# A change to a kernel

A Trainium2 kernel in raw Bass. Each change is traced through the code before it is run; then its result is given, and at the end why.

## The inputs

From the reference program:

~~~python
kernel_name = 'mk_dlrm_tower_d1_rec_r8_2fca9b'
~~~

The reference program's inputs, by name, type and shape:

~~~text
dense_ctx: float32 [512, 16]
ids: int32 [512, 32]
tbl_0: float32 [12500, 256]
tbl_1: float32 [1000, 256]
tbl_2: float32 [1000, 256]
tbl_3: float32 [1250, 256]
tbl_4: float32 [12500, 256]
tbl_5: float32 [12500, 256]
tbl_6: float32 [12500, 256]
tbl_7: float32 [1000, 256]
tbl_8: float32 [12500, 256]
tbl_9: float32 [1000, 256]
tbl_10: float32 [1250, 256]
tbl_11: float32 [1250, 256]
tbl_12: float32 [1000, 256]
tbl_13: float32 [1250, 256]
tbl_14: float32 [1000, 256]
tbl_15: float32 [1000, 256]
tbl_16: float32 [12500, 256]
tbl_17: float32 [1250, 256]
tbl_18: float32 [12500, 256]
tbl_19: float32 [1250, 256]
tbl_20: float32 [12500, 256]
tbl_21: float32 [1250, 256]
tbl_22: float32 [1250, 256]
tbl_23: float32 [1000, 256]
tbl_24: float32 [1000, 256]
tbl_25: float32 [1250, 256]
tbl_26: float32 [1250, 256]
tbl_27: float32 [1250, 256]
tbl_28: float32 [1250, 256]
tbl_29: float32 [1250, 256]
tbl_30: float32 [1000, 256]
tbl_31: float32 [1000, 256]
W_top1: float32 [512, 512]
b_top1: float32 [512]
W_top2: float32 [512, 256]
b_top2: float32 [256]
W_top3: float32 [256, 1]
~~~

## The kernel

This version passes the check below.

~~~python
from contextlib import ExitStack
import concourse.bass as bass
from concourse import mybir
F32 = mybir.dt.float32
I32 = mybir.dt.int32
U8 = mybir.dt.uint8
ALU = mybir.AluOpType
ACT = mybir.ActivationFunctionType
P = 128
FIELDS = 32
QUADS = P // FIELDS
BATCH = 512
DIM = 256
CHUNKS = DIM // P
GROUPS = BATCH // QUADS
SLOTS = FIELDS // QUADS
H1 = 512
H2 = 256
N1 = H1 // P
N2 = H2 // P
DENSE = 16
ROW_BYTES = DIM * 4
BLOCK = 128
BLOCKS = BATCH // BLOCK
BLOCK_GROUPS = BLOCK // QUADS
HOT = 4
COLD = FIELDS - HOT
HOT_CHUNKS = 8
HOT_BATCH = BATCH - BLOCK
UNITS = HOT * (BLOCKS - 1)
UNIT_STEPS = HOT_CHUNKS * CHUNKS
MASKS = 3
OWN = QUADS * COLD
BLOCK_FETCHES = (BLOCK_GROUPS,) + (BLOCK_GROUPS - HOT,) * (BLOCKS - 1)
FIRST_FETCH = tuple(sum(BLOCK_FETCHES[:b]) for b in range(BLOCKS))
FETCHES = sum(BLOCK_FETCHES)
PAIRS = FETCHES // 2
RING = 24
PARTS = ((0, 14), (14, 24), (24, 32))
SINGLE = (43, 83, 109)
SP_ROWS = 320
ACT_ROWS = P * len(SINGLE) - SP_ROWS
ACT_ROW_PAIRS = range(10, 42)
LOAD = 32
GATHERED = tuple(n for n in range(FETCHES) if n not in SINGLE)
IDLE_AT = {46: 8, 51: 8, 53: 8, 55: 8, 56: 8}
IDLE_PASSES = 17
def block_of(fetch):
    return max(b for b in range(BLOCKS) if fetch >= FIRST_FETCH[b])
def group_of(fetch):
    b = block_of(fetch)
    return BLOCK_GROUPS * b + fetch - FIRST_FETCH[b]
def groups_by(pair):
    fetch = 2 * pair + 2
    return group_of(fetch) if fetch < FETCHES else GROUPS
def last_pair(b):
    return (FIRST_FETCH[b] + BLOCK_FETCHES[b]) // 2 - 1
def dots_by_pair():
    at = {}
    for b in range(BLOCKS):
        for n, (_, end) in enumerate(PARTS):
            if (b, n) >= (BLOCKS - 1, len(PARTS) - 2):
                continue
            first = next(pair for pair in range(PAIRS) if groups_by(pair) >= BLOCK_GROUPS * b + end) + 2
            pieces = ((0, 4), (4, 8)) if n == len(PARTS) - 1 else ((0, 2), (2, 4), (4, 6), (6, 8))
            for i, piece in enumerate(pieces):
                at.setdefault(first + i, []).append((len(PARTS) * b + n, piece))
    return at
DOTS_AT = dots_by_pair()
BLOCK_READY = {b: last_pair(b) + 4 for b in range(BLOCKS - 1)}
def mlp_stages():
    at = {}
    for b, ready in BLOCK_READY.items():
        if b < BLOCKS - 2:
            for n in range(2 * N1):
                at.setdefault(ready + n, []).append(("h1", b, n // 2, n % 2, 2))
            for m in range(N2):
                at.setdefault(ready + 2 * N1 + 1 + m, []).append(("h2", b, m))
            at.setdefault(ready + 2 * N1 + 4, []).append(("y", b))
        else:
            for m in range(N1):
                at.setdefault(ready + m, []).append(("h1", b, m, 0, 1))
            for m in range(N2):
                at.setdefault(ready + N1 + 1, []).append(("h2", b, m))
            at.setdefault(ready + N1 + 3, []).append(("y", b))
    return at
MLP_AT = mlp_stages()
def lookups_by_pair():
    at = {}
    pair = 1
    for unit in range(UNITS):
        first = 0
        for steps in (5, 5, 6) if unit in (0, 1, 2, 3, 8, 11) else (4, 4, 4, 4):
            at[pair] = (unit, first, first + steps)
            first += steps
            pair += 1
    return at
LOOKUP_AT = lookups_by_pair()
UNIT_END = {unit: pair for pair, (unit, _, end) in LOOKUP_AT.items() if end == UNIT_STEPS}
UNIT_START = {unit: pair for pair, (unit, first, _) in LOOKUP_AT.items() if first == 0}
LOAD_AT = {1: ("table", 1, 0), 2: ("table", 1, 1), 4: ("table", 2, 0), 5: ("table", 2, 1), 6: ("ids", 1),
           7: ("table", 3, 0), 8: ("table", 3, 1), 9: ("ids", 2),
           **{10 + n: ("w1", n) for n in range(SLOTS)}, 18: ("w2",)}
def tower_kernel(nc, ids, single_ids, hot_ids, hot_tables, tables, dense, w1, w2, vectors, y):
    hot_rows = hot_tables.shape[1] // HOT_CHUNKS
    with ExitStack() as ctx:
        def sb(name, shape, dt=F32):
            return ctx.enter_context(nc.sbuf_tensor(name, shape, dt))
        def psum(name, shape):
            return ctx.enter_context(nc.psum_tensor(name, shape, F32))
        def sem(name):
            return ctx.enter_context(nc.semaphore(name))
        ids_sb = sb("ids_sb", [P, 2, FETCHES], I32)
        idx = sb("idx", [P, FETCHES], I32)
        ident = sb("ident", [P, P])
        rows = sb("rows", [P, RING, DIM])
        single_sb = sb("single_sb", [1, 2, SP_ROWS + ACT_ROWS], I32)
        row_at = sb("row_at", [1, SP_ROWS + ACT_ROWS], I32)
        single_rows = sb("single_rows", [P, len(SINGLE), DIM])
        hot_ids_sb = sb("hot_ids_sb", [P, BLOCKS - 1, HOT, BLOCK], I32)
        hot_number_i = sb("hot_number_i", [P, HOT_CHUNKS], I32)
        hot_number = sb("hot_number", [P, HOT_CHUNKS])
        hot_sb = sb("hot_sb", [P, HOT, HOT_CHUNKS, DIM])
        mask = sb("mask", [P, MASKS, HOT_CHUNKS, BLOCK])
        hot_xt = sb("hot_xt", [P, CHUNKS, HOT_BATCH, HOT])
        xt = sb("xt", [P, 2, CHUNKS, 2, QUADS, FIELDS])
        last_xt = sb("last_xt", [P, BLOCKS - 1, CHUNKS, HOT, QUADS, FIELDS])
        z = sb("z", [P, SLOTS, BATCH])
        w1_sb = sb("w1_sb", [P, SLOTS, H1])
        w2_sb = sb("w2_sb", [P, N1, H2])
        vec_sb = sb("vec_sb", [P, N1 + 2 * N2])
        h1 = sb("h1", [P, N1, BLOCK])
        h2 = sb("h2", [P, N2, BLOCK])
        y_row = sb("y_row", [1, BATCH])
        single_u8 = single_rows[:].bitcast(U8)
        tables_u8 = tables.rearrange("r d -> (r d)").bitcast(U8)
        b1 = vec_sb[:, 0:N1]
        b2 = vec_sb[:, N1:N1 + N2]
        w3 = vec_sb[:, N1 + N2:N1 + 2 * N2]
        xt_ps = psum("xt_ps", [P, 2, CHUNKS, 2, P])
        gram_ps = psum("gram_ps", [P, 3, 16, FIELDS])
        hot_ps = psum("hot_ps", [P, 4, BLOCK])
        act_ps = psum("act_ps", [P, 4, BLOCK])
        dve_ps = psum("dve_ps", [P, 4, BLOCK])
        h1_ps = [act_ps[:, 0, :], dve_ps[:, 0, :], act_ps[:, 1, :], dve_ps[:, 1, :]]
        h2_ps = [act_ps[:, 2, :], dve_ps[:, 2, :]]
        y_ps = dve_ps[0:1, 3, :]
        ids_loaded = sem("ids_loaded")
        single_loaded = sem("single_loaded")
        hot_ids_loaded = [sem(f"hot_ids_loaded_{n}") for n in range(BLOCKS - 1)]
        hot_loaded = [[sem(f"hot_loaded_{l}_{n}") for n in range(2)] for l in range(HOT)]
        dense_loaded = sem("dense_loaded")
        w1_loaded = sem("w1_loaded")
        w2_loaded = sem("w2_loaded")
        vec_loaded = sem("vec_loaded")
        idx_ready = sem("idx_ready")
        row_summed = sem("row_summed")
        row_at_ready = sem("row_at_ready")
        ident_zeroed = sem("ident_zeroed")
        ident_ready = sem("ident_ready")
        numbered = sem("numbered")
        number_ready = sem("number_ready")
        mask_ready = sem("mask_ready")
        looked_up = sem("looked_up")
        hot_copied = sem("hot_copied")
        rows_landed = [sem(f"rows_landed_{n}") for n in range(RING)]
        single_landed = [sem(f"single_landed_{n}") for n in range(len(SINGLE))]
        transposed = sem("transposed")
        xt_ready = sem("xt_ready")
        xt_last_dve = sem("xt_last_dve")
        xt_last_act = sem("xt_last_act")
        hot_placed = sem("hot_placed")
        hot_placed_last = sem("hot_placed_last")
        gram_done = sem("gram_done")
        z_dve = sem("z_dve")
        z_act = sem("z_act")
        h1_done = sem("h1_done")
        h1_act = sem("h1_act")
        h1_dve = sem("h1_dve")
        h2_done = sem("h2_done")
        h2_act = sem("h2_act")
        h2_dve = sem("h2_dve")
        y_done = sem("y_done")
        y_copied = sem("y_copied")
        y_stored = sem("y_stored")
        z_by_quad = z[:].rearrange("p s (g q) -> p q g s", q=QUADS)
        def first_group(part):
            return BLOCK_GROUPS * (part // len(PARTS)) + PARTS[part % len(PARTS)][0]
        def end_group(part):
            return BLOCK_GROUPS * (part // len(PARTS)) + PARTS[part % len(PARTS)][1]
        def copy_dots(copy, quads, part, piece):
            first, end = first_group(part), end_group(part)
            for q, jq in [(q, jq) for q in quads for jq in range(QUADS)][piece[0]:piece[1]]:
                lo = 1 if jq == 0 else 0
                last = copy(
                    z_by_quad[FIELDS * jq:FIELDS * (jq + 1), q, first:end, lo:SLOTS],
                    gram_ps[FIELDS * q:FIELDS * (q + 1), part % 3, 0:end - first, SLOTS * jq + lo:SLOTS * (jq + 1)])
            return last
        def copy_own(copy, pair, places):
            bank = pair % 2
            if block_of(2 * pair) == 0:
                return copy(xt[:, bank, :, places].rearrange("p k l q f -> p (k l q f)"),
                            xt_ps[:, bank, :, places].rearrange("p k l r -> p (k l r)"))
            return copy(xt[:, bank, :, places].rearrange("p k l q f -> p (k l) q f")[:, :, :, 0:COLD],
                        xt_ps[:, bank, :, places, 0:OWN].rearrange("p k l (q f) -> p (k l) q f", q=QUADS))
        def copy_shared(copy, fetch, ps, chunks, count):
            b = block_of(fetch)
            field = fetch - FIRST_FETCH[b]
            to = last_xt[:, b - 1, chunks].rearrange("p k g q f -> p k (g q) f")
            return copy(to[:, :, :, field:field + count].rearrange("p k s f -> p k f s"), ps)
        def place_hot(copy, pair):
            s = QUADS * group_of(2 * pair) - BLOCK
            return copy(xt[:, pair % 2].rearrange("p k l q f -> p k (l q) f")[:, :, :, COLD:FIELDS],
                        hot_xt[:, :, s:s + 2 * QUADS, :])
        def place_hot_last(copy, b):
            s = BLOCK * b - QUADS * HOT
            return copy(last_xt[:, b - 1].rearrange("p k g q f -> p k (g q) f")[:, :, :, COLD:FIELDS],
                        hot_xt[:, :, s:s + QUADS * HOT, :])
        def fetch_rows(engine, kind, lo, hi):
            _, starts = nc.values_load_multi_w_load_instructions(
                row_at[:, lo:hi], engines=[kind], min_val=0, max_val=(tables.shape[0] - 1) * ROW_BYTES,
                skip_runtime_bounds_check_because="each DMA checks its own address against the table's end")
            for n, start in enumerate(starts):
                at, p = divmod(lo + n, P)
                yield engine.dma_start(single_u8[p:p + 1, at, :], tables_u8[bass.ds(start, ROW_BYTES)]
                                       ).then_inc(single_landed[at], 16)
        block = ctx.enter_context(nc.Block())
        @block.sync
        def _(sp):
            sp.dma_start(ids_sb[:], ids).then_inc(ids_loaded, 16)
            sp.dma_start(single_sb[:], single_ids).then_inc(single_loaded, 16)
            sp.wait_ge(row_at_ready, 1)
            for lo in range(0, SP_ROWS, LOAD):
                for _ in fetch_rows(sp, mybir.EngineType.SP, lo, min(lo + LOAD, SP_ROWS)):
                    pass
            sp.wait_ge(y_copied, BLOCKS)
            sp.dma_start(y.rearrange("b o -> o b"), y_row[:]).then_inc(y_stored, 16)
            sp.wait_ge(y_stored, 16)
        @block.gpsimd
        def _(pool):
            nc.gpsimd.iota(hot_number_i[:], pattern=[[1, HOT_CHUNKS]], base=0,
                           channel_multiplier=HOT_CHUNKS).then_inc(numbered, 1)
            nc.gpsimd.memset(ident[:], 0.0).then_inc(ident_zeroed, 1)
            pool.wait_ge(ident_zeroed, 1)
            nc.gpsimd.affine_select(out=ident[:], in_=ident[:], compare_op=ALU.not_equal, fill=1.0,
                                    base=0, pattern=[[-1, P]], channel_multiplier=1).then_inc(ident_ready, 1)
            pool.wait_ge(idx_ready, 1)
            for n, fetch in enumerate(GATHERED):
                if n == RING:
                    pool.wait_ge(idx_ready, 2)
                if n >= RING:
                    pool.wait_ge(transposed, GATHERED[n - RING] + 1)
                pool.indirect_dma_start(rows[:, n % RING, :], None, tables,
                                        bass.IndirectOffsetOnAxis(idx[:, fetch:fetch + 1], 0)
                                        ).then_inc(rows_landed[n % RING], 16)
        @block.tensor
        def _(pe):
            def fetched(fetch):
                if fetch in SINGLE:
                    n = SINGLE.index(fetch)
                    pe.wait_ge(single_landed[n], 16 * P)
                    return single_rows[:, n, :]
                n = GATHERED.index(fetch)
                pe.wait_ge(rows_landed[n % RING], 16 * (n // RING + 1))
                return rows[:, n % RING, :]
            def transpose_fetch(fetch):
                x = fetched(fetch)
                for k in range(CHUNKS):
                    last = nc.tensor.transpose(xt_ps[:, fetch // 2 % 2, k, fetch % 2, :], x[:, P * k:P * (k + 1)],
                                               ident[:])
                last.then_inc(transposed, 1)
            def gram_group(g, group_xt):
                b, at = divmod(g, BLOCK_GROUPS)
                n = max(n for n in range(len(PARTS)) if at >= PARTS[n][0])
                part = len(PARTS) * b + n
                if at == PARTS[n][0] and part >= 3:
                    pe.wait_ge(z_dve, part - 2)
                    pe.wait_ge(z_act, part - 2)
                for k in range(CHUNKS):
                    for q in range(QUADS):
                        x = group_xt[:, k, q, :]
                        last = nc.tensor.matmul(gram_ps[FIELDS * q:FIELDS * (q + 1), part % 3, at - PARTS[n][0], :],
                                                x, x, start=(k == 0), stop=(k == CHUNKS - 1))
                last.then_inc(gram_done, 1)
            def gram_fetch(fetch):
                gram_group(group_of(fetch), xt[:, fetch // 2 % 2, :, fetch % 2])
            def gram_last(b):
                pe.wait_ge(hot_placed_last, b)
                for n in range(HOT):
                    gram_group(BLOCK_GROUPS * (b + 1) - HOT + n, last_xt[:, b - 1, :, n])
            def wait_placed(pair):
                if block_of(2 * pair) > 0:
                    pe.wait_ge(hot_placed, pair - last_pair(0))
            def gram_pair(pair):
                pe.wait_ge(xt_ready, pair + 1)
                wait_placed(pair)
                for place in range(2):
                    gram_fetch(2 * pair + place)
                b = block_of(2 * pair)
                if b and pair == last_pair(b):
                    gram_last(b)
            def look_up(unit, first, end):
                l, b = unit % HOT, unit // HOT
                for step in range(first, end):
                    k, c = divmod(step, HOT_CHUNKS)
                    if step == 0:
                        pe.wait_ge(mask_ready, unit + 1)
                        if unit:
                            pe.wait_ge(hot_copied, unit)
                    if b == 0 and k == 0 and c % (HOT_CHUNKS // 2) == 0:
                        pe.wait_ge(hot_loaded[l][2 * c // HOT_CHUNKS], 16)
                    last = nc.tensor.matmul(hot_ps[:, k, :], hot_sb[0:hot_rows, l, c, P * k:P * (k + 1)],
                                            mask[0:hot_rows, unit % MASKS, c, :],
                                            start=(c == 0), stop=(c == HOT_CHUNKS - 1))
                if end == UNIT_STEPS:
                    last.then_inc(looked_up, 1)
            def idle(passes):
                for _ in range(passes):
                    nc.tensor.transpose(hot_ps[:, 0, :], ident[:], ident[:])
            def h1_part(b, m, n, count):
                if n == 0:
                    if m == 0 and b:
                        pe.wait_ge(h2_act, b)
                    elif m == 1 and b:
                        pe.wait_ge(y_copied, b)
                    elif m >= 2:
                        pe.wait_ge(h1_dve if m % 2 else h1_act, 2 * b + 1)
                if n == 0 and m == 0:
                    parts = len(PARTS) * (b + 1)
                    pe.wait_ge(z_dve, parts)
                    pe.wait_ge(z_act, parts)
                    if b == 0:
                        pe.wait_ge(dense_loaded, 16)
                        pe.wait_ge(w1_loaded, 16 * SLOTS)
                for s in range(SLOTS // count * n, SLOTS // count * (n + 1)):
                    last = nc.tensor.matmul(h1_ps[m], w1_sb[:, s, P * m:P * (m + 1)],
                                            z[:, s, BLOCK * b:BLOCK * (b + 1)],
                                            start=(s == 0), stop=(s == SLOTS - 1))
                if n == count - 1:
                    last.then_inc(h1_done, 1)
            def h2_part(b, m):
                if b == 0:
                    pe.wait_ge(w2_loaded, 16)
                pe.wait_ge(h1_act, 2 * b + 2)
                for k in range(N1):
                    if m == 0 and k == N1 - 1:
                        pe.wait_ge(h1_dve, 2 * b + 2)
                    last = nc.tensor.matmul(h2_ps[m], w2_sb[:, k, P * m:P * (m + 1)],
                                            h1[:, k, :], start=(k == 0), stop=(k == N1 - 1))
                last.then_inc(h2_done, 1)
            def y_all(b):
                if b == 0:
                    pe.wait_ge(vec_loaded, 16)
                pe.wait_ge(h2_dve, b + 1)
                for m in reversed(range(N2)):
                    if m == 0:
                        pe.wait_ge(h2_act, b + 1)
                    last = nc.tensor.matmul(y_ps, w3[:, m:m + 1], h2[:, m, :],
                                            start=(m == N2 - 1), stop=(m == 0))
                last.then_inc(y_done, 1)
            def mlp_at(pair):
                for kind, *what in MLP_AT.get(pair, ()):
                    if kind == "h1":
                        h1_part(*what)
                    elif kind == "h2":
                        h2_part(*what)
                    else:
                        y_all(*what)
            pe.wait_ge(ident_ready, 1)
            for place in range(2):
                transpose_fetch(place)
            for pair in range(1, PAIRS - 1):
                for place in range(2):
                    transpose_fetch(2 * pair + place)
                gram_pair(pair - 1)
                if pair in LOOKUP_AT:
                    look_up(*LOOKUP_AT[pair])
                mlp_at(pair)
                if pair in IDLE_AT:
                    if pair == min(IDLE_AT):
                        pe.wait_ge(hot_copied, UNITS)
                    idle(IDLE_AT[pair])
            gram_pair(PAIRS - 2)
            transpose_fetch(FETCHES - 2)
            pe.wait_ge(xt_ready, PAIRS)
            wait_placed(PAIRS - 1)
            gram_fetch(FETCHES - 2)
            x = fetched(FETCHES - 1)
            for k in range(CHUNKS):
                last = nc.tensor.transpose(xt_ps[:, k, 0, 0, :], x[:, P * k:P * (k + 1)], ident[:])
            last.then_inc(transposed, 1)
            pe.wait_ge(xt_last_dve, 1)
            pe.wait_ge(xt_last_act, 1)
            gram_fetch(FETCHES - 1)
            gram_last(BLOCKS - 1)
            idle(IDLE_PASSES)
            b = BLOCKS - 1
            for m in range(N1):
                h1_part(b, m, 0, 1)
            for m in range(N2):
                h2_part(b, m)
            y_all(b)
        def last_own(copy, k):
            return copy(xt[:, (PAIRS - 1) % 2, k, 1, :, 0:COLD],
                        xt_ps[:, k, 0, 0, 0:OWN].rearrange("p (q f) -> p q f", q=QUADS))
        def last_shared(copy, k):
            return copy_shared(copy, FETCHES - 1, xt_ps[:, k, 0:1, 0:1, OWN:P], slice(k, k + 1), 1)
        @block.vector
        def _(dve):
            dve.wait_ge(ids_loaded, 16)
            for lo, hi in ((0, RING + 1), (RING + 1, FETCHES)):
                nc.vector.tensor_tensor(idx[:, lo:hi], ids_sb[:, 0, lo:hi], ids_sb[:, 1, lo:hi],
                                        ALU.add).then_inc(idx_ready, 1)
            dve.wait_ge(single_loaded, 16)
            nc.vector.tensor_tensor(row_at[:], single_sb[:, 0, :], single_sb[:, 1, :],
                                    ALU.add).then_inc(row_summed, 1)
            dve.wait_ge(row_summed, 1)
            nc.vector.tensor_scalar(row_at[:], row_at[:], ROW_BYTES, None, ALU.mult).then_inc(row_at_ready, 1)
            dve.wait_ge(numbered, 1)
            nc.vector.tensor_copy(hot_number[:], hot_number_i[:]).then_inc(number_ready, 1)
            def make_mask(unit):
                l, b = unit % HOT, unit // HOT
                if unit == 0:
                    dve.wait_ge(number_ready, 1)
                if l == 0:
                    dve.wait_ge(hot_ids_loaded[b], 16)
                if unit >= MASKS:
                    dve.wait_ge(looked_up, unit - MASKS + 1)
                for c in range(HOT_CHUNKS):
                    last = nc.vector.tensor_scalar(mask[0:hot_rows, unit % MASKS, c, :],
                                                   hot_ids_sb[0:hot_rows, b, l, :],
                                                   hot_number[0:hot_rows, c:c + 1], None, ALU.is_equal)
                last.then_inc(mask_ready, 1)
            def copy_pair(pair):
                dve.wait_ge(transposed, 2 * pair + 2)
                if block_of(2 * pair):
                    copy_shared(nc.vector.tensor_copy, 2 * pair, xt_ps[:, pair % 2, :, :, OWN:P],
                                slice(0, CHUNKS), 2)
                copy_own(nc.vector.tensor_copy, pair, slice(0, 2)).then_inc(xt_ready, 1)
            def dots(part, piece):
                dve.wait_ge(gram_done, end_group(part))
                last = copy_dots(nc.vector.tensor_copy, (0, 1), part, piece)
                if piece[1] == 8:
                    last.then_inc(z_dve, 1)
            def h1_relu(b, m):
                dve.wait_ge(h1_done, N1 * b + m + 1)
                nc.vector.tensor_scalar(h1[:, m, :], h1_ps[m], b1[:, m:m + 1], 0.0,
                                        ALU.add, ALU.max).then_inc(h1_dve, 1)
            def h2_relu(b):
                dve.wait_ge(h2_done, N2 * b + 2)
                nc.vector.tensor_scalar(h2[:, 1, :], h2_ps[1], b2[:, 1:2], 0.0,
                                        ALU.add, ALU.max).then_inc(h2_dve, 1)
            def y_copy(b):
                dve.wait_ge(y_done, b + 1)
                nc.vector.tensor_copy(y_row[:, BLOCK * b:BLOCK * (b + 1)], y_ps).then_inc(y_copied, 1)
            def mlp_behind(pair):
                for kind, b, *what in MLP_AT.get(pair - 1, ()):
                    if kind == "h1" and what[0] % 2 and what[1] == what[2] - 1:
                        h1_relu(b, what[0])
                    elif kind == "h2" and what[0] == 1:
                        h2_relu(b)
                    elif kind == "y":
                        y_copy(b)
            for pair in range(PAIRS - 1):
                copy_pair(pair)
                if pair == 2:
                    dve.wait_ge(vec_loaded, 16)
                if pair == 0:
                    make_mask(0)
                    make_mask(1)
                for unit in range(2, UNITS):
                    if pair == UNIT_START[unit] - 2:
                        make_mask(unit)
                for part, piece in DOTS_AT.get(pair, ()):
                    dots(part, piece)
                mlp_behind(pair)
            part = len(PARTS) * BLOCKS - 1
            dots(part - 1, (0, 4))
            dve.wait_ge(transposed, FETCHES - 1)
            copy_shared(nc.vector.tensor_copy, FETCHES - 2, xt_ps[:, (PAIRS - 1) % 2, :, 0:1, OWN:P],
                        slice(0, CHUNKS), 1)
            copy_own(nc.vector.tensor_copy, PAIRS - 1, slice(0, 1)).then_inc(xt_ready, 1)
            dots(part - 1, (4, 8))
            dve.wait_ge(transposed, FETCHES)
            last_own(nc.vector.tensor_copy, 0)
            last_shared(nc.vector.tensor_copy, 0).then_inc(xt_last_dve, 1)
            dots(part, (0, 8))
            b = BLOCKS - 1
            h1_relu(b, 1)
            h1_relu(b, 3)
            h2_relu(b)
            y_copy(b)
        @block.scalar
        def _(act):
            hot_by_row = hot_tables.rearrange("l (p c) d -> l p c d", c=HOT_CHUNKS)
            def load_table(l, n):
                half = slice(n * HOT_CHUNKS // 2, (n + 1) * HOT_CHUNKS // 2)
                act.dma_start(hot_sb[0:hot_rows, l, half, :], hot_by_row[l, :, half, :]).then_inc(hot_loaded[l][n], 16)
            def load_ids(b):
                act.dma_start(hot_ids_sb[0:hot_rows, b].rearrange("p l n -> p (l n)"),
                              hot_ids[b:b + 1, :].to_broadcast([hot_rows, HOT * BLOCK])
                              ).then_inc(hot_ids_loaded[b], 16)
            act.wait_ge(ids_loaded, 16)
            load_ids(0)
            load_table(0, 0)
            load_table(0, 1)
            act.dma_start(vec_sb[:], vectors).then_inc(vec_loaded, 16)
            act.dma_start(z[0:FIELDS, 0, :], dense).then_inc(dense_loaded, 16)
            def load_at(pair):
                if pair in LOAD_AT:
                    kind, *what = LOAD_AT[pair]
                    act.wait_ge(transposed, 2 * pair)
                    if kind == "table":
                        load_table(*what)
                    elif kind == "ids":
                        load_ids(*what)
                    elif kind == "w1":
                        act.dma_start(w1_sb[:, what[0], :], w1[:, what[0], :]).then_inc(w1_loaded, 16)
                    else:
                        act.dma_start(w2_sb[:], w2.rearrange("(k p) n -> p k n", p=P)).then_inc(w2_loaded, 16)
            def all_rows():
                for lo in range(SP_ROWS, SP_ROWS + ACT_ROWS, LOAD):
                    yield from fetch_rows(act, mybir.EngineType.Activation, lo,
                                          min(lo + LOAD, SP_ROWS + ACT_ROWS))
            rows_left = all_rows()
            def some_rows(pair):
                if pair in ACT_ROW_PAIRS:
                    if pair == ACT_ROW_PAIRS[0]:
                        act.wait_ge(row_at_ready, 1)
                    for _ in range(ACT_ROWS // len(ACT_ROW_PAIRS)):
                        next(rows_left)
            def copy_looked_up(unit):
                l, b = unit % HOT, unit // HOT
                act.wait_ge(looked_up, unit + 1)
                nc.scalar.copy(hot_xt[:, :, BLOCK * b:BLOCK * (b + 1), l], hot_ps[:, 0:CHUNKS, :]
                               ).then_inc(hot_copied, 1)
            def place(pair):
                if block_of(2 * pair):
                    act.wait_ge(hot_copied, HOT * block_of(2 * pair))
                    act.wait_ge(gram_done, groups_by(pair - 2))
                    place_hot(nc.scalar.copy, pair).then_inc(hot_placed, 1)
                    b = block_of(2 * pair)
                    if 2 * pair == FIRST_FETCH[b]:
                        place_hot_last(nc.scalar.copy, b).then_inc(hot_placed_last, 1)
            def dots(part, piece):
                act.wait_ge(gram_done, end_group(part))
                last = copy_dots(nc.scalar.copy, (2, 3), part, piece)
                if piece[1] == 8:
                    last.then_inc(z_act, 1)
            def h1_relu(b, m):
                act.wait_ge(h1_done, N1 * b + m + 1)
                nc.scalar.activation(h1[:, m, :], h1_ps[m], ACT.Relu, bias=b1[:, m:m + 1]).then_inc(h1_act, 1)
            def h2_relu(b):
                act.wait_ge(h2_done, N2 * b + 1)
                nc.scalar.activation(h2[:, 0, :], h2_ps[0], ACT.Relu, bias=b2[:, 0:1]).then_inc(h2_act, 1)
            def mlp_behind(pair):
                for kind, b, *what in MLP_AT.get(pair - 1, ()):
                    if kind == "h1" and what[0] % 2 == 0 and what[1] == what[2] - 1:
                        h1_relu(b, what[0])
                    elif kind == "h2" and what[0] == 0:
                        h2_relu(b)
            for pair in range(PAIRS - 1):
                load_at(pair)
                for unit in range(UNITS):
                    if UNIT_END[unit] == pair - 1:
                        copy_looked_up(unit)
                place(pair + 1)
                if pair == 2:
                    act.wait_ge(vec_loaded, 16)
                for part, piece in DOTS_AT.get(pair, ()):
                    dots(part, piece)
                mlp_behind(pair)
                some_rows(pair)
            part = len(PARTS) * BLOCKS - 1
            dots(part - 1, (0, 8))
            act.wait_ge(transposed, FETCHES)
            last_own(nc.scalar.copy, 1)
            last_shared(nc.scalar.copy, 1).then_inc(xt_last_act, 1)
            dots(part, (0, 8))
            b = BLOCKS - 1
            h1_relu(b, 0)
            h1_relu(b, 2)
            h2_relu(b)
def interaction_weights(w_top1, order):
    import numpy as np
    out = np.zeros((QUADS, FIELDS, SLOTS, w_top1.shape[1]), w_top1.dtype)
    number = np.zeros((FIELDS, FIELDS), np.int64)
    i, j = np.triu_indices(FIELDS, k=1)
    number[i, j] = number[j, i] = np.arange(len(i))
    out[j // SLOTS, i, j % SLOTS] = w_top1[number[order[i], order[j]]]
    out[0, :DENSE, 0] = w_top1[len(i):]
    return out.reshape(P, SLOTS, -1)
def kernel(**inputs):
    import numpy as np
    import concourse.bacc as bacc
    from concourse.bass_utils import run_bass_kernel_spmd
    a = {name: np.asarray(x) for name, x in inputs.items()}
    tables = [a[f"tbl_{f}"] for f in range(FIELDS)]
    starts = np.cumsum([0] + [len(t) for t in tables[:-1]]).astype(np.int32)
    by_size = sorted(range(FIELDS), key=lambda f: len(tables[f]))
    order = np.array(sorted(by_size[HOT:]) + by_size[:HOT])
    sample = np.zeros((P, FETCHES), np.int64)
    field = np.zeros((P, FETCHES), np.int64)
    for fetch in range(FETCHES):
        b = block_of(fetch)
        width = COLD if b else FIELDS
        own = QUADS * width
        sample[:own, fetch] = QUADS * group_of(fetch) + np.arange(own) // width
        field[:own, fetch] = order[np.arange(own) % width]
        sample[own:, fetch] = BLOCK * (b + 1) - (P - own) + np.arange(P - own)
        field[own:, fetch] = order[fetch - FIRST_FETCH[b]] if b else 0
    ids = np.stack([a["ids"][sample, field], starts[field]], axis=1)
    dense = np.zeros((FIELDS, BATCH), a["dense_ctx"].dtype)
    dense[:DENSE] = a["dense_ctx"].T
    arrays = {
        "ids": np.ascontiguousarray(ids),
        "single_ids": np.ascontiguousarray(ids[:, :, list(SINGLE)].transpose(1, 2, 0).reshape(1, 2, -1)),
        "hot_ids": np.ascontiguousarray(
            a["ids"][BLOCK:, order[COLD:]].reshape(BLOCKS - 1, BLOCK, HOT).transpose(0, 2, 1).reshape(BLOCKS - 1, -1)),
        "hot_tables": np.stack([tables[f] for f in order[COLD:]]),
        "tables": np.concatenate(tables, axis=0),
        "dense": dense,
        "w1": interaction_weights(a["W_top1"], order),
        "w2": np.ascontiguousarray(a["W_top2"]),
        "vectors": np.ascontiguousarray(np.concatenate(
            [a[n].reshape(-1, P) for n in ("b_top1", "b_top2", "W_top3")], axis=0).T),
    }
    nc = bacc.Bacc("TRN2", target_bir_lowering=False, num_devices=1)
    args = [nc.dram_tensor(name, x.shape, mybir.dt.from_np(x.dtype), kind="ExternalInput").ap()
            for name, x in arrays.items()]
    y = nc.dram_tensor("y", (BATCH, 1), F32, kind="ExternalOutput").ap()
    tower_kernel(nc, *args, y)
    run = run_bass_kernel_spmd(nc, [arrays], core_ids=[0])
    return run.results[0]["y"]
~~~

## The check

Each version is built for the chip and then run in the instruction-level simulator with its race detector on. The run must end, and the outputs must be finite and agree with the reference within bounds. A version can fail by a data race, a semaphore race, a deadlock, NaN or inf, wrong values, a read of memory that it has not written, or a refusal by the build. The simulator fills memory that was never written with NaN and refuses most reads of bytes that still belong to an earlier tile. The race detector takes semaphore waits and drains, with what follows from them, as order. Queue order serves between TensorE's matmuls and transposes, except in the row-tile case below; on another engine it does not order a compute instruction's write after an earlier compute instruction's read, whatever the distance. It also counts as data races, when nothing orders them, two engines on one PSUM bank and 32-partition quadrant, reads included; two matmuls from different row tiles of one tiling mode into one bank and quadrant; and two Pool instructions in which different Q7 cores both read or both write the same 16 partitions, the cores being counted from each operand's start partition. A wait on an engine's compute instruction covers its earlier compute instructions. Most reads of SBUF or PSUM bytes last written under another tensor's name are refused, padding included.

## Change 1, to the kernel above

~~~diff
--- before.py
+++ after.py
@@ -36,15 +36,21 @@
 FETCHES = sum(BLOCK_FETCHES)
 PAIRS = FETCHES // 2
 RING = 24
-PARTS = ((0, 14), (14, 24), (24, 32))
+PARTS = tuple((BLOCK_GROUPS * b + first, BLOCK_GROUPS * b + end) for b in range(BLOCKS)
+              for first, end in (((0, 14), (14, 24), (24, 32)) if b < BLOCKS - 1 else
+                                 ((0, 8), (8, 16), (16, 24), (24, 32))))
+SET = 32
+SETS = BLOCK // SET
+FIRST_SET = len(PARTS) - SETS
 SINGLE = (43, 83, 109)
 SP_ROWS = 320
 ACT_ROWS = P * len(SINGLE) - SP_ROWS
 ACT_ROW_PAIRS = range(10, 42)
 LOAD = 32
 GATHERED = tuple(n for n in range(FETCHES) if n not in SINGLE)
-IDLE_AT = {46: 8, 51: 8, 53: 8, 55: 8, 56: 8}
-IDLE_PASSES = 17
+IDLE_AT = {46: 8, 53: 8}
+SET_AT = {51: 0, 54: 1}
+SUM_AT = {56: (0, 1)}
 def block_of(fetch):
     return max(b for b in range(BLOCKS) if fetch >= FIRST_FETCH[b])
 def group_of(fetch):
@@ -57,14 +63,16 @@
     return (FIRST_FETCH[b] + BLOCK_FETCHES[b]) // 2 - 1
 def dots_by_pair():
     at = {}
-    for b in range(BLOCKS):
-        for n, (_, end) in enumerate(PARTS):
-            if (b, n) >= (BLOCKS - 1, len(PARTS) - 2):
-                continue
-            first = next(pair for pair in range(PAIRS) if groups_by(pair) >= BLOCK_GROUPS * b + end) + 2
-            pieces = ((0, 4), (4, 8)) if n == len(PARTS) - 1 else ((0, 2), (2, 4), (4, 6), (6, 8))
-            for i, piece in enumerate(pieces):
-                at.setdefault(first + i, []).append((len(PARTS) * b + n, piece))
+    for part, (_, end) in enumerate(PARTS[:-2]):
+        ready = next(pair for pair in range(PAIRS) if groups_by(pair) >= end)
+        if part >= FIRST_SET:
+            first, pieces = ready + 1, ((0, 4), (4, 8))
+        elif end % BLOCK_GROUPS == 0:
+            first, pieces = ready + 2, ((0, 4), (4, 8))
+        else:
+            first, pieces = ready + 2, ((0, 2), (2, 4), (4, 6), (6, 8))
+        for i, piece in enumerate(pieces):
+            at.setdefault(first + i, []).append((part, piece))
     return at
 DOTS_AT = dots_by_pair()
 BLOCK_READY = {b: last_pair(b) + 4 for b in range(BLOCKS - 1)}
@@ -130,6 +138,8 @@
         w2_sb = sb("w2_sb", [P, N1, H2])
         vec_sb = sb("vec_sb", [P, N1 + 2 * N2])
         h1 = sb("h1", [P, N1, BLOCK])
+        sums = sb("sums", [P, SETS, H1])
+        adder = sb("adder", [P, SET])
         h2 = sb("h2", [P, N2, BLOCK])
         y_row = sb("y_row", [1, BATCH])
         single_u8 = single_rows[:].bitcast(U8)
@@ -145,6 +155,9 @@
         h1_ps = [act_ps[:, 0, :], dve_ps[:, 0, :], act_ps[:, 1, :], dve_ps[:, 1, :]]
         h2_ps = [act_ps[:, 2, :], dve_ps[:, 2, :]]
         y_ps = dve_ps[0:1, 3, :]
+        hot_bank = hot_ps[:].rearrange("p a b -> p (a b)")
+        last_banks = [gram_ps[:, n].rearrange("p a b -> p (a b)")[:, 0:H1 // 2]
+                      for n in ((len(PARTS) - 2) % 3, (len(PARTS) - 3) % 3)]
         ids_loaded = sem("ids_loaded")
         single_loaded = sem("single_loaded")
         hot_ids_loaded = [sem(f"hot_ids_loaded_{n}") for n in range(BLOCKS - 1)]
@@ -172,6 +185,12 @@
         hot_placed = sem("hot_placed")
         hot_placed_last = sem("hot_placed_last")
         gram_done = sem("gram_done")
+        adder_ready = sem("adder_ready")
+        set_done = sem("set_done")
+        set_copied = sem("set_copied")
+        last_set_done = sem("last_set_done")
+        last_set_act = sem("last_set_act")
+        last_set_dve = sem("last_set_dve")
         z_dve = sem("z_dve")
         z_act = sem("z_act")
         h1_done = sem("h1_done")
@@ -184,12 +203,8 @@
         y_copied = sem("y_copied")
         y_stored = sem("y_stored")
         z_by_quad = z[:].rearrange("p s (g q) -> p q g s", q=QUADS)
-        def first_group(part):
-            return BLOCK_GROUPS * (part // len(PARTS)) + PARTS[part % len(PARTS)][0]
-        def end_group(part):
-            return BLOCK_GROUPS * (part // len(PARTS)) + PARTS[part % len(PARTS)][1]
         def copy_dots(copy, quads, part, piece):
-            first, end = first_group(part), end_group(part)
+            first, end = PARTS[part]
             for q, jq in [(q, jq) for q in quads for jq in range(QUADS)][piece[0]:piece[1]]:
                 lo = 1 if jq == 0 else 0
                 last = copy(
@@ -270,16 +285,15 @@
                                                ident[:])
                 last.then_inc(transposed, 1)
             def gram_group(g, group_xt):
-                b, at = divmod(g, BLOCK_GROUPS)
-                n = max(n for n in range(len(PARTS)) if at >= PARTS[n][0])
-                part = len(PARTS) * b + n
-                if at == PARTS[n][0] and part >= 3:
+                part = max(n for n in range(len(PARTS)) if g >= PARTS[n][0])
+                at = g - PARTS[part][0]
+                if at == 0 and part >= 3:
                     pe.wait_ge(z_dve, part - 2)
                     pe.wait_ge(z_act, part - 2)
                 for k in range(CHUNKS):
                     for q in range(QUADS):
                         x = group_xt[:, k, q, :]
-                        last = nc.tensor.matmul(gram_ps[FIELDS * q:FIELDS * (q + 1), part % 3, at - PARTS[n][0], :],
+                        last = nc.tensor.matmul(gram_ps[FIELDS * q:FIELDS * (q + 1), part % 3, at, :],
                                                 x, x, start=(k == 0), stop=(k == CHUNKS - 1))
                 last.then_inc(gram_done, 1)
             def gram_fetch(fetch):
@@ -326,7 +340,7 @@
                     elif m >= 2:
                         pe.wait_ge(h1_dve if m % 2 else h1_act, 2 * b + 1)
                 if n == 0 and m == 0:
-                    parts = len(PARTS) * (b + 1)
+                    parts = sum(end <= BLOCK_GROUPS * (b + 1) for _, end in PARTS)
                     pe.wait_ge(z_dve, parts)
                     pe.wait_ge(z_act, parts)
                     if b == 0:
@@ -338,6 +352,28 @@
                                             start=(s == 0), stop=(s == SLOTS - 1))
                 if n == count - 1:
                     last.then_inc(h1_done, 1)
+            def multiply_set(n, ps, features):
+                pe.wait_ge(z_dve, FIRST_SET + n + 1)
+                pe.wait_ge(z_act, FIRST_SET + n + 1)
+                first = BLOCK * (BLOCKS - 1) + SET * n
+                for s in range(SLOTS):
+                    q = s % QUADS
+                    last = nc.tensor.matmul(ps[SET * q:SET * (q + 1), :], z[:, s, first:first + SET],
+                                            w1_sb[:, s, features], start=(s < QUADS), stop=(s >= QUADS))
+                return last
+            def first_sets(n):
+                if n:
+                    pe.wait_ge(set_copied, n)
+                multiply_set(n, hot_bank, slice(0, H1)).then_inc(set_done, 1)
+            def add_set(n, m):
+                return nc.tensor.matmul(h1_ps[m][:, SET * n:SET * (n + 1)], sums[:, n, P * m:P * (m + 1)], adder[:])
+            def add_first_set(n):
+                pe.wait_ge(h2_act, BLOCKS - 1)
+                pe.wait_ge(y_copied, BLOCKS - 1)
+                pe.wait_ge(adder_ready, 1)
+                pe.wait_ge(set_copied, n + 1)
+                for m in range(N1):
+                    add_set(n, m)
             def h2_part(b, m):
                 if b == 0:
                     pe.wait_ge(w2_loaded, 16)
@@ -376,9 +412,15 @@
                 if pair in LOOKUP_AT:
                     look_up(*LOOKUP_AT[pair])
                 mlp_at(pair)
+                if pair in SET_AT:
+                    first_sets(SET_AT[pair])
+                for n in SUM_AT.get(pair, ()):
+                    add_first_set(n)
                 if pair in IDLE_AT:
-                    if pair == min(IDLE_AT):
-                        pe.wait_ge(hot_copied, UNITS)
+                    pe.wait_ge(hot_copied, UNITS)
+                    earlier = sum(at < pair for at in SET_AT)
+                    if earlier:
+                        pe.wait_ge(set_copied, earlier)
                     idle(IDLE_AT[pair])
             gram_pair(PAIRS - 2)
             transpose_fetch(FETCHES - 2)
@@ -393,10 +435,17 @@
             pe.wait_ge(xt_last_act, 1)
             gram_fetch(FETCHES - 1)
             gram_last(BLOCKS - 1)
-            idle(IDLE_PASSES)
+            first_sets(SETS - 2)
+            for n, ps in enumerate(last_banks):
+                multiply_set(SETS - 1, ps, slice(H1 // 2 * n, H1 // 2 * (n + 1))).then_inc(last_set_done, 1)
+            add_first_set(SETS - 2)
+            for m in range(N1):
+                if m == 0:
+                    pe.wait_ge(last_set_dve, 1)
+                elif m == N1 // 2:
+                    pe.wait_ge(last_set_act, 1)
+                add_set(SETS - 1, m).then_inc(h1_done, 1)
             b = BLOCKS - 1
-            for m in range(N1):
-                h1_part(b, m, 0, 1)
             for m in range(N2):
                 h2_part(b, m)
             y_all(b)
@@ -438,7 +487,7 @@
                                 slice(0, CHUNKS), 2)
                 copy_own(nc.vector.tensor_copy, pair, slice(0, 2)).then_inc(xt_ready, 1)
             def dots(part, piece):
-                dve.wait_ge(gram_done, end_group(part))
+                dve.wait_ge(gram_done, PARTS[part][1])
                 last = copy_dots(nc.vector.tensor_copy, (0, 1), part, piece)
                 if piece[1] == 8:
                     last.then_inc(z_dve, 1)
@@ -474,7 +523,13 @@
                 for part, piece in DOTS_AT.get(pair, ()):
                     dots(part, piece)
                 mlp_behind(pair)
-            part = len(PARTS) * BLOCKS - 1
+                if pair == UNIT_END[UNITS - 1]:
+                    dve.wait_ge(ident_ready, 1)
+                    for q in range(QUADS):
+                        here = slice(SET * q, SET * (q + 1))
+                        last = nc.vector.tensor_copy(adder[here, :], ident[here, here])
+                    last.then_inc(adder_ready, 1)
+            part = len(PARTS) - 1
             dots(part - 1, (0, 4))
             dve.wait_ge(transposed, FETCHES - 1)
             copy_shared(nc.vector.tensor_copy, FETCHES - 2, xt_ps[:, (PAIRS - 1) % 2, :, 0:1, OWN:P],
@@ -485,6 +540,8 @@
             last_own(nc.vector.tensor_copy, 0)
             last_shared(nc.vector.tensor_copy, 0).then_inc(xt_last_dve, 1)
             dots(part, (0, 8))
+            dve.wait_ge(last_set_done, 1)
+            nc.vector.tensor_copy(sums[:, SETS - 1, 0:H1 // 2], last_banks[0]).then_inc(last_set_dve, 1)
             b = BLOCKS - 1
             h1_relu(b, 1)
             h1_relu(b, 3)
@@ -534,6 +591,9 @@
                 act.wait_ge(looked_up, unit + 1)
                 nc.scalar.copy(hot_xt[:, :, BLOCK * b:BLOCK * (b + 1), l], hot_ps[:, 0:CHUNKS, :]
                                ).then_inc(hot_copied, 1)
+            def copy_set(n):
+                act.wait_ge(set_done, n + 1)
+                nc.scalar.copy(sums[:, n, :], hot_bank).then_inc(set_copied, 1)
             def place(pair):
                 if block_of(2 * pair):
                     act.wait_ge(hot_copied, HOT * block_of(2 * pair))
@@ -543,7 +603,7 @@
                     if 2 * pair == FIRST_FETCH[b]:
                         place_hot_last(nc.scalar.copy, b).then_inc(hot_placed_last, 1)
             def dots(part, piece):
-                act.wait_ge(gram_done, end_group(part))
+                act.wait_ge(gram_done, PARTS[part][1])
                 last = copy_dots(nc.scalar.copy, (2, 3), part, piece)
                 if piece[1] == 8:
                     last.then_inc(z_act, 1)
@@ -570,13 +630,18 @@
                 for part, piece in DOTS_AT.get(pair, ()):
                     dots(part, piece)
                 mlp_behind(pair)
+                if pair - 1 in SET_AT:
+                    copy_set(SET_AT[pair - 1])
                 some_rows(pair)
-            part = len(PARTS) * BLOCKS - 1
+            part = len(PARTS) - 1
             dots(part - 1, (0, 8))
             act.wait_ge(transposed, FETCHES)
             last_own(nc.scalar.copy, 1)
             last_shared(nc.scalar.copy, 1).then_inc(xt_last_act, 1)
             dots(part, (0, 8))
+            copy_set(SETS - 2)
+            act.wait_ge(last_set_done, 2)
+            nc.scalar.copy(sums[:, SETS - 1, H1 // 2:H1], last_banks[1]).then_inc(last_set_act, 1)
             b = BLOCKS - 1
             h1_relu(b, 0)
             h1_relu(b, 2)
~~~

### Trace

1. Hunks in order.
- `PARTS` becomes absolute group ranges, 13 parts; block 3 has four parts (96,104), (104,112), (112,120), (120,128). `SET`=32, `SETS`=4, `FIRST_SET`=9. `IDLE_AT` = {46, 53}, `SET_AT` = {51:0, 54:1}, `SUM_AT` = {56:(0,1)}.
- `dots_by_pair` reschedules the copies of parts 0..10.
- New SBUF `sums` [128,4,512], `adder` [128,32].
- `hot_bank` views `hot_ps` as [128,512]; `last_banks` view `gram_ps[:, 2]` and `gram_ps[:, 1]`, 256 columns each (11%3=2, 10%3=1).
- Six new semaphores.
- `copy_dots`, `gram_group`, `h1_part`, both `dots` use the new `PARTS`.
- PE gains `multiply_set`, `first_sets`, `add_set`, `add_first_set`; block 3's `h1_part` calls and the final `idle` go.
- DVE builds `adder` and copies `last_banks[0]`; ACT gains `copy_set` and copies `last_banks[1]`.

2. Constants. `FIRST_FETCH` = (0,32,60,88), `FETCHES`=116, `PAIRS`=58. In block 3, group = fetch+8, so `groups_by(pair)` = 2·pair+10. `BLOCK_READY` = {0:19, 1:33, 2:47}. Block 2 MLP on PE: h1 at 47..50, h2 at 52, y at 54. Lookups: 6·3+6·4=42 pairs, so `UNIT_END[11]`=42.

3. Dots schedule. Part 8 (end 96): `groups_by(43)`=96, pieces at 45, 46. Part 9 (end 104): ready 47, pieces at 48, 49. Part 10 (end 112): ready 51, pieces 52, 53. Parts 11, 12 lie in the tail. DVE at pair 48 waits `gram_done>=104`; PE's iteration 48 runs `gram_pair(47)` (groups 102, 103), needing only `xt_ready>=48`, given at DVE pair 47. Part 10 at pair 52 is met by `gram_pair(51)` the same way. Group 112 (part 11, iteration 53) waits `z>=9`, done at pair 46. Group 120 (part 12, bank 0, `gram_pair(56)`) waits `z>=10`, covering part 9 in bank 0. `h1_part` counts 3, 6, 9 for b=0..2, as before.

4. `first_sets(0)` at iteration 51: waits `z>=10`, reached at DVE and ACT pair 49, whose needs (`h1_done>=10` for DVE, iteration 48) lie behind. `hot_ps` was last read by `copy_looked_up(11)`; PE waited `hot_copied>=12` at pair 46. Flags: s=0..3 `start` in quadrants 0..3, s=4..7 accumulate. Each start clears only its own quadrant. K=128, one row tile; output [32,512] fp32 fills one bank at partitions 0, 32, 64, 96. Samples 384..415 are groups 96..103, part 9.

5. Hot bank reuse. ACT pair 52: `copy_set(0)` waits `set_done>=1`. PE idle at 53: `earlier`=1, waits `set_copied>=1` before transposing into `hot_ps[:,0]`. ACT pair 52 needs `gram_done>=112` (iteration 52) and `place(53)` needs `groups_by(51)`=112; no cycle. `first_sets(1)` at 54 waits `set_copied>=1`, `z>=11`. ACT pair 53: `place(54)` needs 114 (iteration 53's `gram_pair(52)`, before the idle), `h2_relu(2)` needs iteration 52. DVE pair 53 needs `transposed>=108`, iteration 53. Satisfied. `copy_set(1)` at ACT pair 55; `place(56)` needs 118, from iteration 55.

6. `add_first_set(0)`, `(1)` at iteration 56. Are `act_ps` and `dve_ps` free? `h2_act>=3` covers ACT's last read of `act_ps` (`h2_relu(2)`, after its `h1_relu`s); `y_copied>=3` covers DVE's `y_copy(2)` at pair 55, the last `dve_ps` read. DVE pair 55 needs `transposed>=112` and `y_done>=3` (iterations 55, 54). `set_copied>=2` comes from ACT pair 55. No hang. `adder_ready` rises at DVE pair 42.

7. `adder`. Each `tensor_copy(adder[here, :], ident[here, here])` has input and output on the same 32 partitions; all 128 rows are written, `adder[32q+i, j]` = δ(i,j). DVE reads `ident` for this only after `ident_ready`. `add_set` gives out[f,j] = Σ_q sums[32q+j, n, 128m+f], the sum over the four quadrant partials for sample j. The arithmetic matches `h1_part`.

8. Flags of `add_set`: `matmul(h1_ps[m][:, ...], sums..., adder[:])` passes no `start` or `stop`. The default is not among the printed lines. Two readings. If the default marks a single matmul (first and last), each overwrites its 32 columns; the Trainium skill, "PSUM — Partial Sum Buffer", says a first matmul clears bits over the bank and quadrants but leaves data, so earlier sets stay readable. If no start were set: in `act_ps`, block 2's `h2_part(2,0)` start cleared the bank's bits after slots 0 and 1 were written, and it set only slot 2. In `dve_ps`, `h2_part(2,1)` cleared the bank on all four quadrants and `y_all(2)` cleared quadrant 0, setting only slot 3. Slots 0 and 1 then have clear bits, and each column range is written once, so the matmul overwrites. As far as the bits go, both readings give the right sums.

9. Tail on PE. After `gram_last(3)`, `gram_done`=128. `first_sets(2)` waits `set_copied>=2`, `z>=12` (part 11: DVE pieces (0,4), (4,8); ACT (0,8), both needing 120 from iteration 56). Then `multiply_set(3, ...)` waits `z>=13`, so parts 10, 11 and 12 are fully copied by both engines before banks 2 and 1 are overwritten. DVE's `dots(12)` needs only `gram_done>=128`; ACT's likewise, then `copy_set(2)` waits `set_done>=3`, already issued. Two matmul groups [32,256] per quadrant go to distinct banks.

10. Bank conflicts in the tail. `last_set_done`=1 after the bank 2 group: DVE reads bank 2 while PE writes bank 1; ACT reads bank 1 after 2. Different banks. ACT's own earlier bank 2 reads are covered through `z_act>=13`, and DVE's bank 1 reads through `z_dve`. ACT reads `hot_bank` while PE writes gram banks; nothing writes `hot_ps` after `first_sets(2)`. DVE writes `sums[:,3,0:256]`, ACT `sums[:,3,256:512]` and `sums[:,2]`: disjoint, each written once.

11. Final adds and relus. `add_first_set(2)` waits `set_copied>=3`. m=0,1 read columns 0..255 after `last_set_dve`; m=2,3 read 256..511 after `last_set_act`. `h1_done` goes 13..16. ACT's `h1_relu(3,0)` reads `act_ps` at 13 while PE may write m=2 into `act_ps` slot 1: same bank? PE waits `last_set_act>=1` at m=2, but `h1_relu(3,0)` comes after that increment on ACT. So PE's `add_set(3,2)` and ACT's read of `act_ps[:,0]` have no wait between them.

12. What ordered this before? The removed `h1_part(b, m, 0, 1)` held `pe.wait_ge(h1_dve if m % 2 else h1_act, 2 * b + 1)` for m>=2: m=2 waited `h1_act>=7`, i.e. `h1_relu(3,0)` done, and m=3 waited `h1_dve>=7`. The new loop carries neither. `act_ps` [128,4,128] fp32 is 2048 bytes per partition, one bank, and both accesses span all four quadrants. ACT waits `h1_done>=13` only, ordering its read after m=0, not against m=2; PE's next wait on `h1_act` is in `h2_part`, after m=3. Likewise DVE's `h1_relu(3,1)` reads `dve_ps[:,0]` after `h1_done>=14` while `add_set(3,3)` writes `dve_ps[:,1]` with no `h1_dve` wait. The same skill page warns that two engines on one bank and quadrant collide even on disjoint columns, and the check counts it.

13. Remaining places. SBUF grows by 8 KiB plus 128 bytes per partition; the total is near 134 KiB, far from the limit. PSUM stays at 2+3+1+1+1=8 banks. Each new semaphore has one incrementing engine.

14. Weighing. Counts, schedules and arithmetic hold through the main loop. The fault is in the tail: `add_set(3,2)` against ACT's `h1_relu(3,0)` in `act_ps`, then `add_set(3,3)` against DVE's `h1_relu(3,1)` in `dve_ps`, unordered on every schedule since the `h1_act` and `h1_dve` waits left with `h1_part`. The run is expected to stop at a PSUM bank conflict.

Verdict before the run: it fails with a data race (chance of passing: 4 in 100).

### Result

The version failed with a data race.

~~~text
PsumBankConflict: PSUM bank conflict (core 0): Activation READ(act_ps) and the earlier PE WRITE(act_ps) both use PSUM bank 6, partitions 0-31, and nothing orders them: the earlier instruction is PE instruction #1645 and engine Activation is only synchronized with PE instructions through #1643.
Prior Instruction I-3450 :  PE Matmult wait:S[last_set_act]>=1 out=[dt.float32@act_ps_set+224:[[512, 128], [1, 32]]] in=[dt.float32@adder_set:[[32, 128], [1, 32]], dt.float32@sums_set+1792:[[2048, 128], [1, 128]]] start_tensor_calc=True stop_tensor_calc=True tile_size=(128, 128) tile_position=(0, 0)  update:S[h1_done]++1
Current Instruction I-4490 : ACT Activation wait:S[h1_done]>=13 out=[dt.float32@h1_set:[[512, 128], [1, 128]]] in=[dt.float32@act_ps_set:[[512, 128], [1, 128]], dt.float32@vec_sb_set:[[8, 128], [1, 1]], 1, 0] func=ActivationFunctionType.Relu  update:S[h1_act]++1
~~~

## Trying a fix

Steps 11 and 12 found this. PE #1645 is `add_set(3, 2)`: `act_ps+224` is 128+96, `sums+1792` is 3·512+256. ACT's `h1_relu(3, 0)` waits `h1_done>=13`, ordering it only through #1643. The loop needs the removed `h1_act` and `h1_dve` waits.

~~~diff
--- before.py
+++ after.py
@@ -445,4 +445,6 @@
                 elif m == N1 // 2:
                     pe.wait_ge(last_set_act, 1)
+                if m >= 2:
+                    pe.wait_ge(h1_dve if m % 2 else h1_act, 2 * (BLOCKS - 1) + 1)
                 add_set(SETS - 1, m).then_inc(h1_done, 1)
             b = BLOCKS - 1
~~~

Counts of 7 mark `h1_relu(3, 0)` and `h1_relu(3, 1)`, so m=2 and m=3 write only after those reads. The relus need `h1_done` 13 and 14, raised earlier, and ACT and DVE finish their `last_banks` copies first, so no cycle forms. The eighth increments follow these waits. `h2_part` already waits for 8 on both. The main risk is a hidden fault in the earlier set schedule or in the values, which the trace found sound. Chance of passing: 91 in 100.

The patched version passed the check.

The pass confirms that the restored waits cure the fault, keeping the change's schedule; the patched version was not run on a chip. They are the waits that `h1_part` carried, so they add no surplus order, and give up only the overlap of m=2 and m=3 with the first relus. The `h1_dve` wait mends the `dve_ps` conflict, but no run tested it alone. No other printed place needs mending.

## Why change 1 failed

The Trainium skill, "PSUM — Partial Sum Buffer", gives the deciding rule: two engines must not access one bank and quadrant at once, even on disjoint columns. Before the change, the m>=2 wait in `h1_part` protected these banks.

A chip is exposed: by that page, overlapping accesses raise status 1004 and the reader mostly gets wrong data.

The trace in hindsight. Steps 11 and 12 decided it. Three steps hold a false statement, none affecting the outcome. Step 1: "reschedules the copies of parts 0..10"; parts 0 to 8 keep their pairs and pieces, and only the copies of parts 9 and 10 are placed anew. Step 3: "needing only `xt_ready>=48`"; `gram_pair(47)` also calls `wait_placed`, which needs `hot_placed>=32` (47 − 15). Step 13: "near 134 KiB"; the printed shapes add up to 164,432 bytes per partition, about 161 KiB. Step 8 rested on an unprinted default; the message settles it with `start_tensor_calc=True stop_tensor_calc=True`. The second conflict, `add_set(3,3)` against `h1_relu(3,1)` in `dve_ps`, follows from the code, but no run showed it, since the check stopped at `act_ps`; the patched version closes it with its wait for `h1_dve>=7`. Step 14 lists two faults and misses a third: the lost wait for `h1_dve>=7` also ordered the read of `h1[:, 1, :]` at k=1 in `h2_part(3, 0)` after VectorE's `h1_relu(3, 1)`, while `h2_part` itself waits for `h1_dve` only before k=3. The same restored wait closes that too, though no run showed that failure either.

To carry over. When a helper call is replaced by new matmuls into the same PSUM slots, list the waits the helper carried, and what later reads relied on them. Where several slots share one bank and quadrant, check for each read by another engine and each TensorE write there that one is ordered after the other: either the reader waits for the write, or TensorE waits for the reader.
